# A change to a kernel

A Trainium2 kernel in raw Bass. Each change is traced through the code before it is run; then its result is given, and at the end why.

## The inputs

From the reference program:

~~~python
kernel_name = 'mk_flamingo_gated_d1_seqx_r4_f62d6f'
~~~

The reference program's inputs, by name, type and shape:

~~~text
x: float32 [16, 100, 512]
ctx_2048: float32 [16, 361, 512]
mask_BxS2_bf1: bool [16, 361]
g_xattn: float32 [1]
g_ffn: float32 [1]
L0_xattn_Wq: float32 [512, 512]
L0_xattn_Wk: float32 [512, 128]
L0_xattn_Wv: float32 [512, 128]
L0_xattn_Wo: float32 [512, 512]
L0_ffn_w_gate: float32 [2048, 512]
L0_ffn_w_up: float32 [2048, 512]
L0_ffn_w_down: float32 [512, 2048]
L0_ffn_ln_weight: float32 [2048]
~~~

## The kernel

This version passes the check below. Parts that the changes do not touch are left out, as marked.

~~~python
from contextlib import ExitStack
import concourse.bass as bass
from concourse import mybir
F32 = mybir.dt.float32
F32R = mybir.dt.float32r
BF16 = mybir.dt.bfloat16
U8 = mybir.dt.uint8
U16 = mybir.dt.uint16
ALU = mybir.AluOpType
ACT = mybir.ActivationFunctionType
AX_X = mybir.AxisListType.X
P = 128
B, SQ, D = 16, 100, 512
SK = 361
SKP = SK + 1
CT_BUFS = 3
G, HPG, DH = 4, 4, 32
H = G * HPG
HQ = HPG * SQ
C = D // P
CTW = C * SK + 1
F = 2048
FC = F // P
NJ = F // 512
T = B * SQ
NT, TAIL = T // P, T % P
KT = 121
KT_AT = [0, 120, 240]
KT_USED = [120, 120, 121]
UNITS = len(KT_AT) * G
PAIRS = H // 2
ROWS_S = 3 * DH + 5
ROWS = ROWS_S + 2
XG = 4
WCH = 3 * C
QCH = 1024
QN = WCH * F // QCH
MASKED = float(2 ** 100)
ROUND = float(1.5 * 2 ** 23)
# ... lines 40 to 48 stand in the diff
STORED_K = 2 * SKP * 4
QUANT_BYTES = QCH * 2
NORMALISE_BEHIND = {3: (0, 1), 5: (2,)}
BEHIND = {0: [("t", 2, 4), ("t", 2, 5), ("pv", 2, 0), ("turn", 1, 0), ("t", 2, 6), ("t", 2, 7)],
          1: [("t", 2, 8)],
          2: [("t", 2, 9), ("t", 2, 10)],
          3: [("t", 2, 11), ("pv", 2, 1)],
          4: [("t", 1, 0)],
          5: [("t", 1, 1), ("t", 1, 2), ("pv", 2, 2)],
          6: [("t", 1, 3)],
          7: []}
def flamingo_block(nc, x, ctx_t, mask, gates, wq, wk, wv, wo, w_ffn, ln_w, alibi_q, alibi_k, eye, out):
    base = (nc.sbuf_base + 31) // 32 * 32
    place = [base]
    def at(offset, name, shape, dt):
        return nc.alloc_sbuf_tensor_at(name, shape, dt, offset=offset)
    def size(shape, dt):
        n = 2 if dt == BF16 else 4
        for s in shape[1:]:
            n *= s
        return (n + 31) // 32 * 32
    def new(name, shape, dt):
        t = at(place[0], name, shape, dt)
        place[0] += size(shape, dt)
        return t
    def over(start, *specs):
        got = []
        for name, shape, dt in specs:
            got.append(at(start, name, shape, dt))
            start += size(shape, dt)
        return got, start
    ident = new("ident", [P, P], F32)
    small = new("small", [P, 224], F32)
    ones_keys = new("ones_keys", [P, DH], F32)
    ones_all = new("ones_all", [P, P], F32)
    r_w = place[0]
    w_q = new("w_q", [P, WCH, F], BF16)
    r_o = place[0]
    o_t = new("o_t", [P, HPG, T], F32)
    r_v = place[0]
    v_all = new("v_all", [KT, B, 3 * P], F32)
    r_c = place[0]
    ct = [new(f"ct{i}", [P, CTW], F32) for i in range(CT_BUFS)]
    cth0 = new("cth0", [P, CTW], F32R)
    ctl0 = new("ctl0", [P, CTW], F32R)
    wk_f = new("wk_f", [P, C, P], F32)
    wv_f = new("wv_f", [P, C, P], F32)
    wk_h = new("wk_h", [P, C, P], F32R)
    wk_l = new("wk_l", [P, C, P], F32R)
# ... lines 98 to 101 left out
    qs = [qs_late if i == LATE_SLOT else new(f"qs{i}", [ROWS, G, HQ], F32R) for i in range(SLOTS)]
    ks = [ks_late if i == LATE_SLOT else new(f"ks{i}", [ROWS, G, SKP], F32R) for i in range(SLOTS)]
# ... lines 104 to 106 left out
    cth, ctl = [cth0, cth1], [ctl0, ctl1]
# ... lines 108 to 114 left out
    qhl, e = over(r_o, *((f"qhl{i}", [P, XG, 2, HQ], F32R) for i in range(2)))
    assert e <= r_v
    abs_b = [over(r_o + i * size([P, XG, 2, HQ], F32R), (f"abs_b{i}", [P, F], F32))[0][0] for i in range(2)]
    abs_bufs = [abs_a0, abs_a1, *abs_b]
    (xl0, xl1, xt0), e = over(r_v, ("xl0", [P, C, HQ], F32R), ("xl1", [P, C, HQ], F32R), ("xt0", [SQ, XG, D], F32))
    assert e <= r_c
    (xh0, xt1), r_x = over(r_p, ("xh0", [P, C, HQ], F32R), ("xt1", [SQ, XG, D], F32))
# ... lines 122 to 132 left out
    (aq_f,), e = over(r_x, ("aq_f", [ROWS, G, HQ], F32))
    (mask_u, mask_r), e = over(e, ("mask_u", [B, SK], U8), ("mask_r", [B, SK], F32R))
    assert e <= end_all
    (ak_f,), e = over(r_i, ("ak_f", [ROWS, G, SKP], F32))
    assert e <= r_a
    (wo_f, wo_h, wo_l), e = over(
        r_wo, ("wo_f", [P, HPG, D], F32), ("wo_h", [P, HPG, D], F32R), ("wo_l", [P, HPG, D], F32R))
    assert e <= r_i
    (oh, ol), e = over(r_wo, ("oh", [P, HPG, P], F32R), ("ol", [P, HPG, P], F32R))
# ... lines 142 to 161 left out
    bn6 = [cols(6 * XG) for _ in range(2)]
    mv = [cols(2 * XG) for _ in range(2)]
    var_eps = [cols(XG) for _ in range(2)]
    rstd = [cols(XG) for _ in range(2)]
    w_abs = cols(WCH)
# ... lines 167 to 179 left out
    with ctx:
# ... lines 181 to 188 left out
        const_in = sem("const_in")
# ... lines 190 to 192 left out
        pads_set = sem("pads_set")
        gate_done = sem("gate_done")
        alibi_set = sem("alibi_set")
# ... lines 196 to 201 left out
        x_first = [sem(f"x_first{i}") for i in range(XG)]
        bn_done, mv_done, var_set, rstd_set = sem("bn_done"), sem("mv_done"), sem("var_set"), sem("rstd_set")
        xn_ready, xt_done = sem("xn_ready"), sem("xt_done")
        xh_ready, xl_ready = sem("xh_ready"), sem("xl_ready")
        q_done, qh_ready, ql_ready = sem("q_done"), sem("qh_ready"), sem("ql_ready")
# ... lines 207 to 211 left out
        w_scale_set = sem("w_scale_set")
        quant_loaded = [sem(f"quant_loaded{i}") for i in range(2)]
        quant_step, quant_done = sem("quant_step"), sem("quant_done")
        ct_in = [sem(f"ct_in{i}") for i in range(CT_BUFS)]
        cth_ready, ctl_ready = sem("cth_ready"), sem("ctl_ready")
        k_done, v_done, v_ready = sem("k_done"), sem("v_done"), sem("v_ready")
# ... lines 218 to 244 left out
        def abs_buffer(n):
            return n % 2 if n < ABS_EARLY else 2 + n % 2
        def abs_count(n):
            return (n if n < ABS_EARLY else n - ABS_EARLY) // 2 + 1
# ... lines 249 to 258 left out
        def _(sp):
            def load_x(s):
                if s >= 2:
                    sp.wait_ge(xt_done, (s - 1) * C)
                sp.dma_start(xt[s % 2][:, :, :], x[s * XG:(s + 1) * XG].rearrange("b q d -> q b d")).then_inc(x_in[s % 2], 16)
            for k in range(XG):
                sp.dma_start(xt[0][:, k, :], x[k]).then_inc(x_first[k], 16)
            for dst, src in ((ident[:, :], eye), (gate_in, gates.rearrange("(a n) -> a n", a=1).broadcast_to([P, 2])),
                             (aq_f[96:101, :, :], alibi_q), (ak_f[96:103, :, :], alibi_k), (mask_u[:, :], mask)):
                sp.dma_start(dst, src).then_inc(const_in, 16)
            sp.dma_start(wq_f[:, :, :], wq).then_inc(wq_in, 16)
            load_x(1)
            for dst, src in ((wk_f, wk), (wv_f, wv)):
                for a in range(C):
                    sp.dma_start(dst[32 * a:32 * a + 32, :, :], src[:, a, :].rearrange("(i c) n -> i c n", c=C)).then_inc(wkv_in, 16)
            load_x(2)
            load_x(3)
            sp.wait_ge(mask_set, 1)
            sp.dma_start(m_scratch, mask_r[:, :].bitcast(F32)).then_inc(mask_stored, 16)
            def store_q(s):
                sp.wait_ge(qh_ready, (s + 1) * HPG)
                sp.wait_ge(ql_ready, (s + 1) * HPG)
                for k in range(XG):
                    sp.dma_start(q_scratch[s * XG + k].rearrange("t p n -> p t n"),
                                 qhl[s % 2][:, k, :, :].bitcast(F32)).then_inc(q_stored[s % 2], 16)
            def load_ct(b):
                if b >= CT_BUFS:
                    sp.wait_ge(v_done, b - CT_BUFS + 1)
                    sp.wait_ge(ctl_ready, b - CT_BUFS + 1)
                sp.dma_start(ct[b % CT_BUFS][:, 0:C * SK], ctx_t[b].rearrange("(p c) s -> p (c s)", p=P)).then_inc(ct_in[b % CT_BUFS], 16)
            for s in range(B // XG):
                store_q(s)
                if s == 0:
                    sp.wait_ge(pads_set, 1)
                if s < CT_BUFS:
                    load_ct(s)
            def load_qk(b):
                slot = b % SLOTS
                q, n = q_scratch[b:b + 1], "o t (d g) n -> (o t d) g n"
                for rows, src in ((qs[slot][0:2 * DH], q), (qs[slot][2 * DH:3 * DH], q[:, 0:1])):
                    sp.dma_start(rows.bitcast(F32), src.rearrange(n, g=G)).then_inc(qk_in[slot], 16)
                for third, part in enumerate((0, 0, 1)):
                    sp.dma_start(ks[slot][DH * third:DH * (third + 1)].bitcast(F32),
                                 k_all[:, b, part, :].bitcast(F32)).then_inc(qk_in[slot], 16)
                sp.dma_start(ks[slot][100:101, :, 0:SK].bitcast(F32),
                             m_scratch[b:b + 1].rearrange("(o g) n -> o g n", g=1).broadcast_to([1, G, SK])).then_inc(qk_in[slot], 16)
            for b in range(B):
                if b + CT_BUFS < B:
                    load_ct(b + CT_BUFS)
                if b in QK_STEPS:
                    i = QK_STEPS[b]
                    if i == 0:
                        sp.wait_ge(mask_stored, 16)
                        sp.wait_ge(alibi_set, 6)
                        for k in range(2):
                            sp.wait_ge(q_stored[k], 16 * (B // 2))
                    sp.wait_ge(kl_ready, i + 1)
                    load_qk(i)
            def store_max(b):
                sp.wait_ge(nm_ready, b + 1)
                for part in range(2):
# ... lines 320 to 336 stand in the diff
                    sp.wait_ge(x1_ready, t - 1)
                sp.dma_start(xb[par][0:rows, :], x_rows[bass.ds(t * P, rows)]).then_inc(xb_in[par], 16)
            for b in range(1, B + 1):
                attention_step(b)
                if b == 14:
                    sp.wait_ge(pv_done, 36)
                    load_xb(0, 0)
                    load_xb(1, 1)
            sp.wait_ge(quant_done, QN)
            sp.dma_start(lnw[:, :], ln_w.rearrange("(a n) -> a n", a=1).broadcast_to([P, F])).then_inc(lnw_in, 16)
            def store_out(t, par, rows=P):
                sp.wait_ge(out_ready, t + 1)
                sp.dma_start(out_rows[bass.ds(t * P, rows)], ob[par][0:rows, :]).then_inc(out_stored[par], 16)
            def ffn_step(t, par, turn):
                load_xb(t + 2, par)
                store_out(t, par)
            pairs_loop(sp, 0, 10, ffn_step)
            load_xb(12, 0, TAIL)
            store_out(10, 0)
            store_out(11, 1)
            store_out(12, 0, TAIL)
            sp.wait_ge(out_stored[0], 16 * 7)
            sp.wait_ge(out_stored[1], 16 * 6)
        @block.gpsimd
        def _(pool):
            def passed():
                pool.sem_inc(pool_passed, 1)
            def x_rstd(s, par, turn):
                pool.wait_ge(mv_done, (s + 1) * XG)
                passed()
                nc.gpsimd.tensor_scalar(var_eps[par][0:SQ, :], mv[par][0:SQ, 1:2 * XG:2], LN_EPS, None, ALU.add).then_inc(var_set, 1)
# ... lines 368 to 379 stand in the diff
                buf = quant_in[n % 2][:, :]
                pool.wait_ge(quant_loaded[n % 2], (n // 2 + 1) * 16)
                nc.gpsimd.tensor_scalar(buf, buf, w_scale[:, n // 8:n // 8 + 1], ROUND, ALU.mult, ALU.add).then_inc(quant_step, 1)
                pool.wait_ge(quant_step, n * 2 + 1)
                nc.gpsimd.tensor_scalar(buf, buf, ROUND + 1.0, ROUND - 1.0, ALU.min, ALU.max).then_inc(quant_step, 1)
                pool.wait_ge(quant_step, n * 2 + 2)
                b = min((QUANT_BYTES * (n + 1) - 1) // STORED_K, B - 1)
                pool.wait_ge(qk_in[b % SLOTS], qk_count(b))
                nc.gpsimd.tensor_scalar(w_q[:, n // 2, n % 2 * QCH:(n % 2 + 1) * QCH], buf, -ROUND, 1.0, ALU.add, ALU.mult).then_inc(quant_done, 1)
                if n + 2 < QN:
                    pool.wait_ge(quant_done, n + 1)
# ... lines 391 to 396 stand in the diff
                pool.wait_ge(ln_step, t * 2 + 2)
                passed()
                nc.gpsimd.tensor_scalar(f_ve[0:rows], f_mv[0:rows, 1:2], LN_EPS, None, ALU.add).then_inc(f_rstd_set, 1)
                pool.wait_ge(f_rstd_set, t * 2 + 1)
                nc.gpsimd.tensor_tensor(f_rstd[0:rows], f_ve[0:rows], minus_half[0:rows], ALU.pow).then_inc(f_rstd_set, 1)
            def o_low(t, rows=P):
                pool.wait_ge(oh_ready, t + 1)
                nc.gpsimd.tensor_tensor(ol[:, :, 0:rows], o_t[:, :, bass.ds(t * P, rows)], oh[:, :, 0:rows].bitcast(F32),
                                        ALU.subtract).then_inc(ol_ready, 1)
            def weigh(t, par, blocks, rows=P):
                for j in blocks:
                    if j == 0 and not (isinstance(t, int) and t < 2):
                        pool.wait_ge(y_turned, (t - 1) * 2)
                    pool.wait_ge(h_done, t * NJ + (j + 1))
                    c = slice(512 * j, 512 * j + 512)
                    nc.gpsimd.tensor_tensor(z[par][0:rows, c], h[0:rows, c], lnw[0:rows, c], ALU.mult).then_inc(z_done, 1)
            def rms(t, rows=P):
                pool.wait_ge(rms_sum_set, t + 1)
                passed()
                nc.gpsimd.tensor_scalar(f_var[0:rows], f_cc[0:rows], RMS_EPS, None, ALU.add).then_inc(rms_var_set, 1)
                pool.wait_ge(rms_var_set, t + 1)
                nc.gpsimd.tensor_tensor(f_r[0:rows], f_var[0:rows], minus_half[0:rows], ALU.pow).then_inc(rms_set, 1)
            def keep_x1(t, par, turn, rows=P):
                pool.wait_ge(x1_ready, t + 1)
                if not (isinstance(t, int) and t < 2):
                    pool.wait_ge(out_stored[par], turn * 16)
                passed()
                nc.gpsimd.tensor_copy(ob[par][0:rows, :], x1[par][0:rows, :]).then_inc(x1_kept, 1)
            def ffn_step(t, par, turn, rows=P, ahead=P, ahead2=P):
                weigh(t, par, (0, 1), rows)
                if ahead:
                    ln_rstd(t + 1, ahead)
                weigh(t, par, (2, 3), rows)
                rms(t, rows)
                keep_x1(t, par, turn, rows)
                if ahead2:
                    o_low(t + 2, ahead2)
            o_low(0)
            ln_rstd(0)
            o_low(1)
            pool.wait_ge(lnw_in, 16)
            ffn_steps(pool, ffn_step)
        @block.scalar
        def _(act):
            def copy_high(dst, src, scale=1.0):
                return nc.scalar.activation(dst, src, ACT.Identity, scale=scale)
            def x_high(s):
                for c in range(C):
                    act.wait_ge(xt_done, s * C + (c + 1))
                    if c == 0 and s > 1:
                        act.wait_ge(q_done, (s - 1) * HPG)
                    copy_high(xh[s % 2][:, c, :], bank[c][:, 0:HQ]).then_inc(xh_ready, 1)
            def load_abs(n):
                if n >= 2 and n not in (ABS_EARLY, ABS_EARLY + 1):
                    act.wait_ge(abs_done, n - 1)
                if n in (ABS_EARLY, ABS_EARLY + 1):
                    act.wait_ge(q_stored[n % 2], 16 * (B // 2))
                buf = abs_buffer(n)
                act.dma_start(abs_bufs[buf][:, :], w_ffn[n]).then_inc(abs_loaded[buf], 16)
            def sum_abs(n):
                buf = abs_buffer(n)
                act.wait_ge(abs_loaded[buf], 16 * abs_count(n))
                nc.scalar.activation(abs_bufs[buf][:, :], abs_bufs[buf][:, :], ACT.Abs,
                                     accum_out=w_abs[:, n:n + 1]).then_inc(abs_done, 1)
            def q_high(s, heads):
                for h in heads:
                    act.wait_ge(q_done, s * HPG + (h + 1))
                    if h == 0 and s > 1:
# ... lines 465 to 470 stand in the diff
            act.wait_ge(wkv_in, 32 * C)
            copy_high(wk_h[:, :, :], wk_f[:, :, :]).then_inc(wk_high, 1)
            act.wait_ge(const_in, 80)
            nc.scalar.activation(gate_t, gate_in, ACT.Tanh).then_inc(gate_done, 1)
            load_abs(0)
            load_abs(1)
            for s in range(B // XG):
                q_high(s, (0, 1))
# ... lines 479 to 496 stand in the diff
                act.wait_ge(v_done, b + 1)
                copy_high(v_all[:, b, :], bank[2 + b % 2][0:KT, 0:3 * P]).then_inc(v_ready, 1)
                act.wait_ge(k_done, b + 1)
# ... lines 500 to 510 stand in the diff
                    if j % G == 0 and b > 0:
                        act.wait_ge(pv_done, b * 3 - (2 - j // G))
                    nc.scalar.activation(p_t[:, j, :], bank[j % 2][0:KT, 0:HQ], ACT.Exp).then_inc(exp_done, 1)
            def turned_max(b):
                act.wait_ge(nm_turned, b + 1)
                if b > 0:
                    act.wait_ge(nm_in, b * 32)
                copy_high(nm_t[:, :], wide[1][0:2 * H, 0, 400:400 + SQ]).then_inc(nm_ready, 1)
            def keep_pv(b):
                act.wait_ge(pv_done, b * 3 + 3)
                if b > 0:
                    act.wait_ge(newton_step, b * 2 - 1)
                nc.scalar.activation(sum_kept[:, :], bank[3][:, 0:HQ], ACT.Identity).then_inc(o_copied, 1)
                nc.scalar.activation(o_t[:, :, b * SQ:(b + 1) * SQ], bank[2][:, 0:HQ].rearrange("p (h q) -> p h q", h=HPG),
                                     ACT.Identity).then_inc(o_copied, 1)
            def log_sums(b):
                act.wait_ge(o_copied, b * 2 + 1)
                if not (isinstance(b, int) and b == 0):
                    act.wait_ge(o_ready, b)
                nc.scalar.activation(log_sum[:, :], sum_kept[:, :], ACT.Ln).then_inc(log_ready, 1)
            def inverse_sums(b):
                act.wait_ge(log_ready, b + 1)
                nc.scalar.activation(inv_sum[:, :], log_sum[:, :], ACT.Exp, scale=-1.0).then_inc(inv_ready, 1)
            def o_high(t, rows=P):
                if isinstance(t, int) and t < 2:
                    act.wait_ge(o_ready, 2 if t == 0 else B)
                if not (isinstance(t, int) and t == 0):
                    act.wait_ge(wo_done, t)
                copy_high(oh[:, :, 0:rows], o_t[:, :, bass.ds(t * P, rows)]).then_inc(oh_ready, 1)
            def xq_round(t, rows=P):
                act.wait_ge(scales_ready, t + 1)
                if not (isinstance(t, int) and t == 0):
                    act.wait_ge(xq_turned, t)
                nc.scalar.activation(xq_f[0:rows, :], xd[0:rows, :], ACT.Identity, bias=round_mid[0:rows],
                                     scale=f_s[0:rows]).then_inc(xq_rounded, 1)
            def xq_out(t, rows=P):
                act.wait_ge(xq_turned, t + 1)
                turned = (wide[1][:, 0, :] if isinstance(t, int) and t == 0 else bank[2][:, :]).bitcast(U16)
                nc.scalar.activation(xq[:, :, 0:rows], turned[:, 0:C * P].rearrange("p (c n) -> p c n", c=C)[:, :, 0:rows],
                                     ACT.Identity, bias=minus_mid).then_inc(xq_ready, 1)
            def attention_step(b):
                if b >= 2:
                    exps(b - 2, 4, 5)
                if b >= 3:
                    log_sums(b - 3)
                    inverse_sums(b - 3)
                if 2 <= b <= B:
                    turned_max(b - 1)
                if b == B + 1:
                    xq_round(0)
                if b >= 2:
                    exps(b - 2, 6, 7)
                if b == B + 1:
                    xq_out(0)
                if b >= 2:
                    exps(b - 2, 8, 9, 10, 11)
                if b <= B:
                    exps(b - 1, 0, 1, 2)
                if b >= 2:
                    keep_pv(b - 2)
                if b <= B:
                    exps(b - 1, 3)
            for b in range(B):
                ctx_step(b)
                if b == 12:
# ... lines 576 to 582 stand in the diff
                    act.wait_ge(wo_low, 1)
                    o_high(0)
            log_sums(B - 1)
            inverse_sums(B - 1)
            def silu(t, par, j, rows=P):
                if j == 0:
                    act.wait_ge(c_ready, t * 3 + 1)
                act.wait_ge(gu_done, t * NJ + (j + 1))
                if not (isinstance(t, int) and t == 0 and j < 2):
                    act.wait_ge(h_done, t * NJ + (j - 1))
                nc.scalar.activation(silu_g[j % 2][0:rows, :], wide[j % 2][0:rows, 0, :], ACT.Silu,
                                     scale=f_cg[par][0:rows]).then_inc(silu_done, 1)
            def square(t, n, rows):
                act.wait_ge(h_done, t * NJ + 2 * (n + 1))
                if not (isinstance(t, int) and t == 0 and n == 0):
                    act.wait_ge(sq_done, t * 2 + n)
                if n == 0 and not (isinstance(t, int) and t == 0):
                    act.wait_ge(rms_sum_set, t)
                nc.scalar.activation(sq_junk[0:rows, :], h[0:rows, F // 2 * n:F // 2 * (n + 1)], ACT.Square,
                                     accum_out=f_ssq[0:rows, n:n + 1]).then_inc(sq_done, 1)
            def y_round(t, par, rows=P):
                act.wait_ge(qs_ready, t + 1)
                for n in range(2):
                    half = z[par][0:rows, F // 2 * n:F // 2 * (n + 1)]
                    nc.scalar.activation(half, half, ACT.Identity, bias=round_mid[0:rows],
                                         scale=f_qs[par][0:rows]).then_inc(y_ready, 1)
            def yq_out(t, n, rows=P):
                act.wait_ge(y_turned, t * 2 + (n + 1))
                if n == 0 and not (isinstance(t, int) and t == 0):
                    act.wait_ge(down_done, t)
                nc.scalar.activation(yq[:, 8 * n:8 * n + 8, 0:rows],
                                     bank[2 + n][:, :].bitcast(U16).rearrange("p (c n) -> p c n", c=8)[:, :, 0:rows],
                                     ACT.Identity, bias=minus_mid).then_inc(yq_ready, 1)
            o_high(1)
            nc.scalar.preload_act_table_set("silu_and_others")
            def ffn_step(t, par, turn, rows=P, ahead=P, ahead2=P):
                behind = not (isinstance(t, int) and t == 0)
                silu(t, par, 0, rows)
                silu(t, par, 1, rows)
                if behind:
                    y_round(t - 1, 1 - par)
                square(t, 0, rows)
                silu(t, par, 2, rows)
                if behind:
                    yq_out(t - 1, 0)
                silu(t, par, 3, rows)
                if ahead:
                    xq_round(t + 1, ahead)
                if behind:
                    yq_out(t - 1, 1)
                if ahead:
                    xq_out(t + 1, ahead)
                square(t, 1, rows)
                if ahead2:
                    o_high(t + 2, ahead2)
            ffn_steps(act, ffn_step)
            y_round(12, 0, TAIL)
            yq_out(12, 0, TAIL)
            yq_out(12, 1, TAIL)
        @block.vector
        def _(dve):
            nc.vector.memset(minus_half, -0.5)
            nc.vector.memset(minus_round, -ROUND)
            nc.vector.memset(round_mid, ROUND + MIDDLE)
            nc.vector.memset(minus_mid, -float(MIDDLE))
            nc.vector.memset(ones_all[:, :], 1.0)
            nc.vector.memset(ones_keys[:, :], 1.0).then_inc(consts_set, 1)
            nc.vector.memset(ct[0][:, C * SK:CTW], 0.0)
            nc.vector.memset(ct[1][:, C * SK:CTW], 0.0)
            nc.vector.memset(ct[2][:, C * SK:CTW], 0.0).then_inc(pads_set, 1)
            def stats_x(s, par):
                if s > 0:
                    dve.wait_ge(x_in[par], 16 * ((s + 1) // 2))
                for k in range(XG):
                    if s == 0:
                        dve.wait_ge(x_first[k], 16)
                    nc.vector.bn_stats(bn6[par][0:SQ, 6 * k:6 * k + 6], xt[par][:, k, :]).then_inc(bn_done, 1)
                for k in range(XG):
                    dve.wait_ge(bn_done, XG * s + k + 1)
                    nc.vector.bn_aggr(mv[par][0:SQ, 2 * k:2 * k + 2], bn6[par][0:SQ, 6 * k:6 * k + 6]).then_inc(mv_done, 1)
            def norm_x(s, par):
                dve.wait_ge(rstd_set, s + 1)
                for k in range(XG):
                    nc.vector.tensor_scalar(xt[par][:, k, :], xt[par][:, k, :], mv[par][0:SQ, 2 * k:2 * k + 1],
                                            rstd[par][0:SQ, k:k + 1], ALU.subtract, ALU.mult).then_inc(xn_ready, 1)
            def x_low(s):
                for c in range(C):
                    dve.wait_ge(xh_ready, s * C + c + 1)
                    nc.vector.tensor_tensor(xl[s % 2][:, c, :], bank[c][:, 0:HQ], xh[s % 2][:, c, :].bitcast(F32), ALU.subtract).then_inc(xl_ready, 1)
            def q_low(s, heads):
                for h in heads:
                    dve.wait_ge(qh_ready, s * HPG + h + 1)
                    nc.vector.scalar_tensor_tensor(
# ... lines 676 to 685 stand in the diff
            nc.vector.tensor_tensor(wq_l[:, :, :], wq_f[:, :, :], wq_h[:, :, :].bitcast(F32), ALU.subtract).then_inc(wq_low, 1)
            x_low(0)
            stats_x(1, 1)
            norm_x(1, 1)
            dve.wait_ge(const_in, 80)
            nc.vector.tensor_scalar(mask_r[:, :], mask_u[:, :], -1.0, MASKED, ALU.add, ALU.mult).then_inc(mask_set, 1)
            dve.wait_ge(wk_high, 1)
            nc.vector.tensor_tensor(wk_l[:, :, :], wk_f[:, :, :], wk_h[:, :, :].bitcast(F32), ALU.subtract).then_inc(wk_low, 1)
            for s in range(B // XG):
                q_low(s, (0, 1))
                if s + 1 < B // XG:
                    x_low(s + 1)
                if s + 2 < B // XG:
                    stats_x(s + 2, s % 2)
# ... lines 700 to 708 stand in the diff
                dve.wait_ge(kh_ready, b + 1)
                nc.vector.tensor_tensor(k_all[:, b, 1, :], bank[b % 2][:, 0:SKP], k_all[:, b, 0, :].bitcast(F32), ALU.subtract).then_inc(kl_ready, 1)
            def weight_sums():
                dve.wait_ge(abs_done, WCH)
                nc.vector.tensor_reduce(w_sum, w_abs.rearrange("p (m c) -> p m c", m=3), AX_X, ALU.add).then_inc(wstat, 1)
            def weight_scales():
                dve.wait_ge(w_total, 1)
                nc.vector.tensor_scalar(w_mean, wide[1][:, 1, 400:403], 1.0 / (D * F), Q_EPS, ALU.mult, ALU.max).then_inc(wstat, 1)
                dve.wait_ge(wstat, 2)
                nc.vector.reciprocal(w_scale, w_mean).then_inc(w_scale_set, 1)
                nc.vector.tensor_scalar(w_g, w_mean[:, 0:1], 1.0 / 127.0, None, ALU.mult).then_inc(wstat, 1)
                nc.vector.tensor_scalar(w_u, w_mean[:, 1:2], 1.0 / 127.0, None, ALU.mult).then_inc(wstat, 1)
                dve.wait_ge(gate_done, 1)
                nc.vector.tensor_scalar(w_dg, w_mean[:, 2:3], gate_t[:, 1:2], 1.0 / 127.0, ALU.mult, ALU.mult).then_inc(wstat, 1)
            def largest_scores(b, u):
                dve.wait_ge(s_done, b * PAIRS + (u + 1))
                nc.vector.tensor_reduce(row_max[b % 2][:, 2 * u:2 * u + 2], wide[u % 2][0:SQ, :, 0:SK], AX_X, ALU.max).then_inc(s_maxed, 1)
            def split_max(b):
                dve.wait_ge(s_maxed, b * PAIRS + PAIRS)
                if b > 0:
                    dve.wait_ge(nm_turned, b)
                nc.vector.tensor_scalar(nm_q[:, 0:H], row_max[b % 2][:, :], -1.0, None, ALU.mult).then_inc(nm_split, 1)
                dve.wait_ge(nm_split, b * 2 + 1)
                nc.vector.scalar_tensor_tensor(out=nm_q[:, H:2 * H], in0=row_max[b % 2][:, :], scalar=-1.0,
                                               in1=nm_q[:, 0:H].bitcast(F32), op0=ALU.mult, op1=ALU.subtract).then_inc(nm_split, 1)
            def normalise(b, step):
                if step == 0:
                    dve.wait_ge(inv_ready, b + 1)
                    nc.vector.tensor_tensor(log_sum[:, :], sum_kept[:, :], inv_sum[:, :], ALU.mult).then_inc(newton_step, 1)
                elif step == 1:
                    dve.wait_ge(newton_step, b * 2 + 1)
                    nc.vector.scalar_tensor_tensor(out=log_sum[:, :], in0=log_sum[:, :], scalar=2.0, in1=inv_sum[:, :],
                                                   op0=ALU.subtract, op1=ALU.mult).then_inc(newton_step, 1)
                else:
                    dve.wait_ge(newton_step, b * 2 + 2)
# ... lines 744 to 754 stand in the diff
                        largest_scores(old, u)
                if b == 11:
                    split_max(0)
            split_max(1)
            weight_sums()
            weight_scales()
            for b in range(2, B):
                for u in range(PAIRS):
                    largest_scores(b, u)
                    if b >= 3:
# ... lines 765 to 771 stand in the diff
                r = slice(0, rows)
                dve.wait_ge(wo_done, t + 1)
                dve.wait_ge(xb_in[par], turn * 16 + 16)
                if not (isinstance(t, int) and t < 2):
                    dve.wait_ge(x1_kept, t - 1)
                product = wide[0][:, 0, :] if isinstance(t, int) and t == 0 else bank[0][:, :]
                nc.vector.scalar_tensor_tensor(out=x1[par][r, :], in0=product[r, :], scalar=gate_t[r, 0:1], in1=xb[par][r, :],
                                               op0=ALU.mult, op1=ALU.add).then_inc(x1_ready, 1)
            def x1_stats(t, par, rows=P):
                dve.wait_ge(x1_ready, t + 1)
                nc.vector.bn_stats(f_bn[0:rows], x1[par][0:rows, :]).then_inc(ln_step, 1)
            def x1_mean_var(t, rows=P):
                dve.wait_ge(ln_step, t * 2 + 1)
                dve.sem_inc(dve_passed, 1)
                nc.vector.bn_aggr(f_mv[0:rows], f_bn[0:rows]).then_inc(ln_step, 1)
            def center(t, par, rows=P):
                r = slice(0, rows)
                dve.wait_ge(ln_step, t * 2 + 2)
                if not (isinstance(t, int) and t == 0):
                    dve.wait_ge(xq_rounded, t)
                nc.vector.tensor_scalar(xd[r, :], x1[par][r, :], f_mv[r, 0:1], None, ALU.subtract).then_inc(xd_ready, 1)
            def xd_largest(t, rows=P):
                r = slice(0, rows)
                dve.wait_ge(xd_ready, t + 1)
                nc.vector.tensor_reduce(f_am[r], xd[r, :], AX_X, ALU.max, apply_absolute_value=True).then_inc(scale_step, 1)
            def xq_scales(t, par, rows=P):
                r = slice(0, rows)
                dve.wait_ge(f_rstd_set, t * 2 + 2)
                dve.wait_ge(scale_step, t * 3 + 1)
                nc.vector.tensor_scalar(f_amc[r], f_am[r], f_rstd[r], Q_EPS, ALU.mult, ALU.max).then_inc(scale_step, 1)
                dve.wait_ge(scale_step, t * 3 + 2)
                nc.vector.reciprocal(f_inv[r], f_amc[r]).then_inc(scale_step, 1)
                nc.vector.tensor_scalar(f_cg[par][r], f_amc[r], w_g[r], None, ALU.mult).then_inc(c_ready, 1)
                dve.wait_ge(scale_step, t * 3 + 3)
                nc.vector.tensor_scalar(f_s[r], f_inv[r], f_rstd[r], 127.0, ALU.mult, ALU.mult).then_inc(scales_ready, 1)
            def h_factors(t, par, rows=P):
                r = slice(0, rows)
                nc.vector.tensor_scalar(f_c[par][r], f_amc[r], w_u[r], None, ALU.mult).then_inc(c_ready, 1)
                dve.wait_ge(c_ready, t * 3 + 2)
                nc.vector.tensor_scalar(f_c2[par][r], f_c[par][r], f_c[par][r], 1.0 / F, ALU.mult, ALU.mult).then_inc(c_ready, 1)
            def by_up(t, j, rows=P):
                r = slice(0, rows)
                dve.wait_ge(silu_done, t * NJ + (j + 1))
                if j == 0 and not (isinstance(t, int) and t == 0):
                    dve.wait_ge(z_done, t * NJ)
                    dve.wait_ge(sq_done, t * 2)
                nc.vector.tensor_tensor(h[r, 512 * j:512 * j + 512], silu_g[j % 2][r, :], wide[j % 2][r, 1, :], ALU.mult).then_inc(h_done, 1)
            def largest(t, par, n, rows=P):
                r = slice(0, rows)
# ... lines 821 to 883 left out
        def _(pe):
# ... lines 885 to 892 left out
            def turn_x(s):
                for c in range(C):
                    for k in range(XG):
                        if c == 0:
                            pe.wait_ge(xn_ready, XG * s + k + 1)
# ... lines 898 to 901 left out
            def project_q(s, heads):
# ... lines 903 to 905 left out
                for h in heads:
                    if s > 0:
                        pe.wait_ge(ql_ready, HPG * (s - 1) + h + 1)
                    cs = slice(h * P, (h + 1) * P)
                    three_pass(bank4[h][:, 0:HQ], [((wq_h[:, c, cs], wq_l[:, c, cs]), (xh[s % 2][:, c, :], xl[s % 2][:, c, :]))
                                                   for c in range(C)]).then_inc(q_done, 1)
            pe.wait_ge(const_in, 80)
            turn_x(0)
            for s in range(B // XG):
                project_q(s, (0, 1))
                if s + 1 < B // XG:
                    turn_x(s + 1)
                project_q(s, (2, 3))
            def ctx_step(b):
                tile = ct[b % CT_BUFS]
                pe.wait_ge(ct_in[b % CT_BUFS], 16 * (b // CT_BUFS + 1))
# ... lines 922 to 927 left out
                mm.then_inc(v_done, 1)
                pe.wait_ge(ctl_ready, b + 1)
                if b >= 2:
                    pe.wait_ge(kl_ready, b - 1)
                three_pass(bank[b % 2][:, 0:SKP], [((wk_h[:, c, :], wk_l[:, c, :]),
                                                    (cth[b % 2][:, c * SK:c * SK + SKP], ctl[b % 2][:, c * SK:c * SK + SKP]))
                                                   for c in range(C)]).then_inc(k_done, 1)
# ... lines 935 to 938 left out
            def scores(b, u):
                if u == 0:
                    pe.wait_ge(qk_in[b % SLOTS], qk_count(b))
                if b == 2 and u == 1:
                    pe.wait_ge(w_scale_set, 1)
# ... lines 944 to 947 left out
                for k in range(2):
                    g, h = divmod(2 * u + k, HPG)
                    mm = nc.tensor.matmul(wide[u % 2][0:SQ, k, 0:SKP], qs[b % SLOTS][0:ROWS_S, g, h * SQ:(h + 1) * SQ],
                                          ks[b % SLOTS][0:ROWS_S, g, :], start=True, stop=True)
                mm.then_inc(s_done, 1)
            def scores_t(b, j):
# ... lines 954 to 961 left out
                nc.tensor.matmul(bank[j % 2][0:KT, 0:HQ], ks[b % SLOTS][:, g, KT_AT[kt]:KT_AT[kt] + KT], qs[b % SLOTS][:, g, :],
# ... lines 963 to 978 left out
            def behind(b, u):
                for kind, old, n in BEHIND[u]:
# ... lines 981 to 984 left out
                    elif kind == "pv":
# ... lines 986 to 989 left out
            pe.wait_ge(pads_set, 1)
# ... lines 991 to 1006 left out
            def attention_out(t, rows=P):
# ... lines 1008 to 1014 left out
                three_pass(dst[0:rows, :], [((oh[:, h, 0:rows], ol[:, h, 0:rows]), (wo_h[:, h, :], wo_l[:, h, :]))
                                                for h in range(HPG)]).then_inc(wo_done, 1)
# ... lines 1017 to 1109 left out
    one, none = np.ones_like(keys), np.zeros_like(keys)
    rows_k = np.repeat(np.stack([keys, keys, one, one, none, one, one]), G, 1)
    return rows_q.reshape(5, G, HQ), rows_k.reshape(7, G, SKP), np.eye(P, dtype=np.float32)
def kernel(x, ctx_2048, mask_BxS2_bf1, g_xattn, g_ffn, L0_xattn_Wq, L0_xattn_Wk, L0_xattn_Wv, L0_xattn_Wo,
# ... lines 1114 to 1120 left out
    wq = by_chunk(L0_xattn_Wq).reshape(P, C, G, HPG, DH).transpose(0, 1, 3, 4, 2).reshape(P, C, D)
    wo = np.asarray(L0_xattn_Wo).reshape(G, HPG, DH, D).transpose(0, 2, 1, 3).reshape(P, HPG, D)
# ... lines 1123 to 1142 left out
~~~

## The check

Each version is built for the chip and then run in the instruction-level simulator with its race detector on. The run must end, and the outputs must be finite and agree with the reference within bounds. A version can fail by a data race, a semaphore race, a deadlock, NaN or inf, wrong values, a read of memory that it has not written, or a refusal by the build. The simulator fills memory that was never written with NaN and refuses most reads of bytes that still belong to an earlier tile.

## Change 1, to the kernel above

~~~diff
--- before.py
+++ after.py
@@ -40,9 +40,9 @@
 MIDDLE = 2 ** 14
 LN_EPS, Q_EPS, RMS_EPS = 1e-5, 1e-5, 1e-6
 ABS_EARLY = 4
-ABS_AT = {1: 4, 3: 5, 5: 6, 7: 7, 9: 8, 11: 9, 13: 10, 14: 11}
+ABS_AT = {0: 2, 1: 3, 2: 4, 4: 5, 6: 6, 8: 7, 10: 8, 11: 9, 13: 10, 14: 11}
 SCORES_AT = {8 + i: (i // 4, 2 * (i % 4)) for i in range(8)}
-QK_STEPS = {4: 0, 6: 1, 9: 2}
+QK_STEPS = {5: 0, 9: 1, 13: 2}
 SLOTS = 4
 LATE_SLOT = 3
 STEPS = B + 2
@@ -320,17 +320,20 @@
                     sp.dma_start(qs[b % SLOTS][ROWS_S + part:ROWS_S + part + 1, :, :].bitcast(F32).rearrange("p g (h q) -> p (g h) q", h=HPG),
                                  nm_t[H * part:H * part + H, :].bitcast(F32)).then_inc(nm_in, 16)
             def attention_step(b):
-                store_max(b - 1)
                 if b == 1:
+                    store_max(0)
                     sp.wait_ge(kl_ready, B)
+                    store_max(1)
                     for to, start in ((qs_late[96:101], qs[0][96:101]), (ks_late[96:103], ks[0][96:103])):
                         sp.dma_start(to.bitcast(F32), start.bitcast(F32)).then_inc(qk_in[LATE_SLOT], 16)
                     sp.wait_ge(qk_in[LATE_SLOT], 32)
                     load_qk(LATE_SLOT)
-                elif b < B - 2:
+                elif b > 2:
+                    store_max(b - 1)
+                if 2 <= b < B - 2:
                     sp.wait_ge(st_done, (b - 1) * UNITS)
                     load_qk(b + 2)
-                if b == 2:
+                if b == 8:
                     sp.dma_start(wo_f[:, :, :], wo).then_inc(wo_in, 16)
             def load_xb(t, par, rows=P):
                 if not (isinstance(t, int) and t < 2):
@@ -368,12 +371,17 @@
                 pool.wait_ge(var_set, s + 1)
                 nc.gpsimd.tensor_tensor(rstd[par][0:SQ, :], var_eps[par][0:SQ, :],
                                         minus_half[0:SQ, :].broadcast_to([SQ, XG]), ALU.pow).then_inc(rstd_set, 1)
+            def constant_rows(i):
+                pool.wait_ge(const_in, 80)
+                nc.gpsimd.tensor_copy(qs[i][96:101, :, :], aq_f[96:101, :, :]).then_inc(alibi_set, 1)
+                nc.gpsimd.tensor_copy(ks[i][96:103, :, :], ak_f[96:103, :, :]).then_inc(alibi_set, 1)
             pool.wait_ge(consts_set, 1)
             for s in range(B // XG):
                 x_rstd(s, s % 2, s // 2)
+                if s > 0:
+                    constant_rows(s - 1)
             pool.wait_ge(alibi_set, 6)
-            pool.wait_ge(w_scale_set, 1)
-            pool.wait_ge(q_done, B // XG * HPG)
+            pool.wait_ge(v_done, B - 2)
             def load_quant(n):
                 nc.gpsimd.dma_start(quant_in[n % 2][:, :], w_ffn[n // 2, :, n % 2 * QCH:(n % 2 + 1) * QCH]).then_inc(quant_loaded[n % 2], 16)
             def quantise(n):
@@ -391,6 +399,7 @@
                     load_quant(n + 2)
             load_quant(0)
             load_quant(1)
+            pool.wait_ge(w_scale_set, 1)
             for n in range(QN):
                 quantise(n)
             def ln_rstd(t, rows=P):
@@ -465,6 +474,11 @@
                         act.wait_ge(q_stored[s % 2], 16 * XG * (s // 2))
                     copy_high(qhl[s % 2][:, :, 0, h * SQ:(h + 1) * SQ], bank4[h][:, 0:HQ].rearrange("p (b q) -> p b q", b=XG),
                               scale=float(DH) ** -0.5).then_inc(qh_ready, 1)
+            def split_ctx(b):
+                act.wait_ge(ct_in[b % CT_BUFS], 16 * (b // CT_BUFS + 1))
+                if b >= 2:
+                    act.wait_ge(k_done, b - 1)
+                copy_high(cth[b % 2][:, :], ct[b % CT_BUFS][:, :]).then_inc(cth_ready, 1)
             act.wait_ge(wq_in, 16)
             copy_high(wq_h[:, :, :], wq_f[:, :, :]).then_inc(wq_high, 1)
             x_high(0)
@@ -479,18 +493,15 @@
                 if s + 1 < B // XG:
                     x_high(s + 1)
                 q_high(s, (2, 3))
-                if s > 0:
+                if 0 < s < 3:
                     sum_abs(s - 1)
-                    if s + 1 < ABS_EARLY:
-                        load_abs(s + 1)
-            sum_abs(ABS_EARLY - 1)
-            def split_ctx(b):
-                act.wait_ge(ct_in[b % CT_BUFS], 16 * (b // CT_BUFS + 1))
-                if b >= 2:
-                    act.wait_ge(k_done, b - 1)
-                copy_high(cth[b % 2][:, :], ct[b % CT_BUFS][:, :]).then_inc(cth_ready, 1)
+                    load_abs(s + 1)
+                if s == 2:
+                    nc.scalar.preload_act_table_set("natural_log_exp_and_others")
+                    act.wait_ge(pads_set, 1)
+                    split_ctx(0)
             def ctx_step(b):
-                if b in ABS_AT and ABS_AT[b] + 1 < WCH:
+                if ABS_EARLY <= ABS_AT.get(b, WCH) + 1 < WCH:
                     load_abs(ABS_AT[b] + 1)
                 if b + 1 < B:
                     split_ctx(b + 1)
@@ -500,11 +511,6 @@
                 copy_high(k_all[:, b, 0, :], bank[b % 2][:, 0:SKP]).then_inc(kh_ready, 1)
                 if b in ABS_AT:
                     sum_abs(ABS_AT[b])
-            nc.scalar.preload_act_table_set("natural_log_exp_and_others")
-            act.wait_ge(pads_set, 1)
-            load_abs(ABS_EARLY)
-            split_ctx(0)
-            act.wait_ge(q_done, B // XG * HPG)
             def exps(b, *units):
                 for j in units:
                     act.wait_ge(st_done, b * UNITS + (j + 1))
@@ -576,7 +582,7 @@
                     turned_max(0)
             for b in range(1, STEPS):
                 attention_step(b)
-                if b == 4:
+                if b == 9:
                     act.wait_ge(wo_in, 16)
                     copy_high(wo_h[:, :, :], wo_f[:, :, :]).then_inc(wo_high, 1)
                 if b == B - 2:
@@ -676,10 +682,9 @@
                         out=qhl[s % 2][:, :, 1, h * SQ:(h + 1) * SQ], in0=bank4[h][:, 0:HQ].rearrange("p (b q) -> p b q", b=XG),
                         scalar=float(DH) ** -0.5, in1=qhl[s % 2][:, :, 0, h * SQ:(h + 1) * SQ].bitcast(F32),
                         op0=ALU.mult, op1=ALU.subtract).then_inc(ql_ready, 1)
-            def constant_rows():
-                for i in (0, 1, 2):
-                    nc.vector.tensor_copy(qs[i][96:101, :, :], aq_f[96:101, :, :]).then_inc(alibi_set, 1)
-                    nc.vector.tensor_copy(ks[i][96:103, :, :], ak_f[96:103, :, :]).then_inc(alibi_set, 1)
+            def ctx_low(b):
+                dve.wait_ge(cth_ready, b + 1)
+                nc.vector.tensor_tensor(ctl[b % 2][:, :], ct[b % CT_BUFS][:, :], cth[b % 2][:, :].bitcast(F32), ALU.subtract).then_inc(ctl_ready, 1)
             stats_x(0, 0)
             norm_x(0, 0)
             dve.wait_ge(wq_high, 1)
@@ -700,9 +705,8 @@
                 q_low(s, (2, 3))
                 if s + 2 < B // XG:
                     norm_x(s + 2, s % 2)
-            def ctx_low(b):
-                dve.wait_ge(cth_ready, b + 1)
-                nc.vector.tensor_tensor(ctl[b % 2][:, :], ct[b % CT_BUFS][:, :], cth[b % 2][:, :].bitcast(F32), ALU.subtract).then_inc(ctl_ready, 1)
+                if s == 2:
+                    ctx_low(0)
             def ctx_step(b):
                 if b + 1 < B:
                     ctx_low(b + 1)
@@ -744,11 +748,8 @@
                     o = o_t[:, :, bass.ds(b * SQ, SQ)]
                     nc.vector.scalar_tensor_tensor(out=o, in0=o, scalar=-1.0, in1=log_sum[:, :].rearrange("p (h q) -> p h q", h=HPG),
                                                    op0=ALU.mult, op1=ALU.mult).then_inc(o_ready, 1)
-            ctx_low(0)
             for b in range(B):
                 ctx_step(b)
-                if b == 1:
-                    constant_rows()
                 if b in SCORES_AT:
                     old, first = SCORES_AT[b]
                     for u in range(first, first + 2):
@@ -765,7 +766,7 @@
                         for step in NORMALISE_BEHIND.get(u, ()):
                             normalise(b - 3, step)
                 split_max(b)
-                if b == 5:
+                if b == 10:
                     dve.wait_ge(wo_high, 1)
                     nc.vector.tensor_tensor(wo_l[:, :, :], wo_f[:, :, :], wo_h[:, :, :].bitcast(F32), ALU.subtract).then_inc(wo_low, 1)
             def residual(t, par, turn, rows=P):
~~~

### Trace

1. The hunks in order.
- H1: `ABS_AT` gains chunks 2 and 3 at steps 0 and 1; `QK_STEPS` moves `load_qk` 0, 1, 2 to SP steps 5, 9, 13.
- H2: SP `attention_step`: `store_max(0)` and `store_max(1)` both at `b == 1`, none at `b == 2`; the `wo_f` load moves from b=2 to b=8. Touches `nm_ready`, `nm_in`, `qk_in[3]`, `wo_in`.
- H3: `constant_rows(i)` moves to GpSimd: reads `aq_f`, `ak_f`, writes `qs[i][96:101]`, `ks[i][96:103]`, increments `alibi_set`. The pool waits on `w_scale_set` and `q_done >= 16` are replaced by `v_done >= 14`.
- H4: the pool wait on `w_scale_set` now follows the two `load_quant`.
- H5, H6: `split_ctx(0)` runs at s=2; `sum_abs(2)` and `sum_abs(3)` move into `ctx_step`.
- H7: the ACT block with `load_abs(ABS_EARLY)`, `split_ctx(0)` and `wait_ge(q_done, 16)` is removed.
- H8: the `wo_h` copy moves from b=4 to b=9.
- H9, H10, H11: DVE loses `constant_rows`; `ctx_low(0)` runs at s=2.
- H12: the `wo_l` subtraction moves from b=5 to b=10.

2. Absolute sums. In the s loop, s=1 does `sum_abs(0)`, `load_abs(2)`, and s=2 does `sum_abs(1)`, `load_abs(3)`. In `ctx_step`, b=0 gives 2+1=3, below `ABS_EARLY`, so no load, then `sum_abs(2)`. b=1 gives 4: `load_abs(4)`, then `sum_abs(3)`. b=2 loads 5 and sums 4; b=4 loads 6 and sums 5; b=13 loads 11 and sums 10; b=14 gives 12, no load, and sums 11. A step outside the table gives 13 and loads nothing. All 12 chunks are loaded before they are summed. `load_abs(6)` waits `abs_done >= 5`, and sums 0 to 4 were issued by b=2. `load_abs(4)` waits `q_stored[0] >= 128`; the four `store_q` precede every later SP wait on ACT's context steps, so the wait can be met.

3. Early `split_ctx(0)`: can it close a cycle? ACT at s=2 waits `ct_in[0] >= 16`. SP issues `load_ct(0)` after `store_q(0)`, which needs only `qh_ready`, `ql_ready >= 4`. DVE's `ctx_low(0)` waits `cth_ready >= 1`, which ACT gives after `q_high(2, (2,3))`; that needs `ql_ready` of s=1 and `xl_ready`, all earlier on DVE. No cycle. `cth0` and `ctl0` come from `new`, so they are not laid over phase-one buffers by any printed line.

4. Removed ACT wait `q_done >= 16`. `q_high(3, (2,3))` waits `q_done >= 3*4+4 = 16` before `ctx_step(0)`, so `split_ctx(1)` into `cth1` is still behind the last projection on PE. DVE's `ctx_low(1)` follows `cth_ready >= 2`, which inherits this.

5. GpSimd's new instructions. Operands are SBUF only, as the Trainium skill, "GPSIMD Engine Reference", requires: this engine has no PSUM access. The reads are covered by `wait_ge(const_in, 80)`, five DMAs of 16. `alibi_set` reaches 6 from three calls of two, now from one engine. Readers of the rows: SP waits `alibi_set >= 6` at i=0, before `load_qk(0)`, and PE reaches them through `qk_in`. Whether the builder accepts a GpSimd copy into an `F32R` tile: the Trainium skill does not say.

6. The time of those writes. Before, `constant_rows` ran on DVE at context step 1, after `q_low(3)`, so after every projection. Now `constant_rows(0)` runs after `x_rstd(1)`, ordered behind `mv_done >= 8`; `constant_rows(2)` behind `mv_done >= 16`. Do `qs[0..2]`, `ks[0..2]` share bytes with a phase-one buffer? They come from `new`, but this kernel lays buffers over such regions: `(xh0, xt1), r_x = over(r_p, ...)` and `aq_f` at `r_x`. `xh0` spans partitions 96 to 102 and is read by `project_q(2)`. Where `r_p`, `r_i`, `xh1` and `wq_f`, `wq_h`, `wq_l` lie is in lines 98 to 132, left out. The unchanged `load_qk` is held until `q_stored` is complete, which also guards `q_scratch` and so does not decide the question.

7. `load_quant(0)` and `load_quant(1)` now wait `alibi_set >= 6` and `v_done >= 14`, not `w_scale_set`. `w_scale_set` implied `abs_done >= 12`, and sat after DVE's whole context loop, so after `kl_ready = 16` was issued. `v_done >= 14` implies that PE finished V for b=13, and that SP's `ct` loads up to 13 landed. It leaves unordered, among others: `sum_abs(10)` and `sum_abs(11)` on `abs_b`, `ct` slots 2 and 0 (b=14, 15), `cth`, `ctl`, `wk_h`, `wv_f`. If `quant_in` lies over any of these, the DMA writes race. `abs_a0` and `abs_a1` are safe: their last use is `sum_abs(3)` at ACT step 1, and `v_done >= 14` follows PE's wait on `kl_ready` for far later steps. `aq_f` and `ak_f` are safe by `alibi_set >= 6`, and the kept waits point at buffers of that kind. The `quant_in` allocation is left out. `quantise` still reads `w_scale` behind its wait.

8. `store_max` order. Calls are 0, 1 at b=1, then 2 to 15 for b=3 to 16: all sixteen, once each. `store_max(1)` waits `nm_ready >= 2`, which ACT gives in `attention_step(2)`, after `exps(0, 0..5)`. These need `st_done >= 6` for batch 0. By `BEHIND`, `("t", 1, 0..3)` come after all the scores of batch 1, and `("t", 2, 4)`, `("t", 2, 5)`, then `("turn", 1, 0)` behind `scores(2, 0)`. `scores(2, 0)` needs `qk_in[2]`, loaded at SP step 13, earlier than `store_max(1)`. Slot 3 is first needed by `scores(3, 0)`, after that turn. `nm_turned >= 2` needs `split_max(1)`, which precedes `weight_sums` on DVE. `nm_in >= 32` comes from `store_max(0)`. The wait is met without slot 3.

9. `QK_STEPS`. `load_qk(0)` at step 5 follows `load_ct(8)`, which waits `v_done >= 6`; PE needs it at `SCORES_AT[8]`. `load_qk(1)` at step 9 follows `load_ct(12)` (`v_done >= 10`) and is needed at step 12. Step 13 has no `load_ct` and waits `kl_ready >= 3`. Each load is issued before its user can block its precondition.

10. `nm_in` counts. Each `store_max(b)` waits for `turned_max(b)`, which waits `nm_in >= 32b`, so one pair is in flight at a time. Slot reuse: `load_qk(4)` at b=2 still waits `st_done >= 12`.

11. The `wo` chain. SP loads at b=8 after `st_done >= 84`, later than before (`st_done >= 12`), so any overlay under `wo_f` is freer. ACT waits `wo_in` after step 9; SP's b=8 needs `nm_ready >= 8`, given at ACT step 8. DVE waits `wo_high` after `split_max(10)`; ACT's step 9 needs `o_ready >= 6`, from `normalise(5)` at DVE b=8, and `nm_turned >= 9`, from `split_max(8)`. ACT waits `wo_low` only at b=14. The chain closes.

12. Weighing. No printed line shows a deadlock or a miscounted semaphore. Two accesses lose ordering: the early GpSimd row writes of step 6 and the early `quant_in` loads of step 7, both decided by allocations left out; a fault there would appear as a data race. On the printed lines the riskiest new access is `load_quant(0)`, held by `pool.wait_ge(v_done, B - 2)` together with `pool.wait_ge(alibi_set, 6)`. The forecast is a narrow pass, with a data race as the next most likely outcome.

Verdict before the run: it passes the check (chance of passing: 52 in 100).

### Result

The version failed with a data race.

~~~text
RaceCondition: Serialization hazard (Pool instruction with Q7 core 6 reading SBUF partitions 96-111 then Pool instruction with Q7 core 0 reading SBUF partitions 96-111): the earlier instruction is Pool instruction #9 and engine Pool is only synchronized with Pool instructions through #8 when the current instruction issues; two Q7 cores both reading, or both writing, the same 16 SBUF partitions at the same time can corrupt data and hang the Pool engine (seen on trn2 hardware). Make the Pool engine wait for the earlier instruction's completion before it issues the current one.
Earlier instruction:
I-465 :  PL TensorTensor wait:S[var_set]>=2 out=[dt.float32@small_50_set+84:[[224, 100], [1, 4]]] in=[dt.float32@small_50_set+76:[[224, 100], [1, 4]], dt.float32@small_50_set+4:[[224, 100], [0, 4]]] op=AluOpType.pow  update:S[rstd_set]++1
Current instruction:
I-467 :  PL TensorCopy wait:S[const_in]>=80 out=[dt.float32r@qs0_69_set+153600:[[1600, 5], [1, 1600]]] in=[dt.float32@aq_f_101_set+153600:[[1600, 5], [1, 1600]]]  update:S[alibi_set]++1
~~~

## Trying a fix

The message pairs Pool instruction #9, the `pow` of `x_rstd(1)` (I-465), with the first copy of `constant_rows(0)` (I-467). The `pow` starts at partition 0 over 100 partitions, so its core 6 handles 96-99; the copy starts at partition 96, so its core 0 reads there. `wait_ge(var_set, 2)` covers only #8, and `const_in` orders neither against Pool. H3's calls to `constant_rows(s - 1)` put the copy directly behind the `pow`. Its completion is `rstd_set >= i + 2`. The same slip stands in reverse: the copies of `constant_rows(0)` and `constant_rows(1)` precede `x_rstd(2)` and `x_rstd(3)`, held only by `mv_done`. Waits at both ends of `constant_rows` supply both orders and keep the copies on Pool; the two copies share start partition 96.

~~~diff
--- before.py
+++ after.py
@@ -374,6 +374,8 @@
             def constant_rows(i):
                 pool.wait_ge(const_in, 80)
+                pool.wait_ge(rstd_set, i + 2)
                 nc.gpsimd.tensor_copy(qs[i][96:101, :, :], aq_f[96:101, :, :]).then_inc(alibi_set, 1)
                 nc.gpsimd.tensor_copy(ks[i][96:103, :, :], ak_f[96:103, :, :]).then_inc(alibi_set, 1)
+                pool.wait_ge(alibi_set, i * 2 + 2)
             pool.wait_ge(consts_set, 1)
             for s in range(B // XG):
~~~

At `i = s - 1`, `rstd_set` reaches `i + 2` exactly when the `pow` of `x_rstd(s)` completes, and `alibi_set` reaches `2 * i + 2` when both copies complete, so every change of start partition is fenced. Both counts come from instructions already issued on Pool, so no cycle arises. The main risk is a fault hidden so far: the early row writes or the early `quant_in` loads may overlap buffers whose placement is left out. A pass is somewhat more likely. Chance of passing: 64 in 100.

The patched version passed the check.

The run confirms that the two waits clear the reported race and that no further fault shows; the patched version was not run on a chip. The patch cures the fault: each wait is for the completion of a Pool instruction. It gives up the overlap of the copies with the `pow` before them and the `x_rstd` after them. The closing wait was not tested alone, and at `i = 2` it repeats `pool.wait_ge(alibi_set, 6)`.

## Why change 1 failed

The rule comes from the message: two Q7 cores must not both read, or both write, the same 16 partitions at once, though the instructions share no bytes. Before the change VectorE made these copies, so no Pool copy stood beside `x_rstd`. The Trainium skill, "GPSIMD Engine Reference", says consecutive Pool instructions are no barrier between cores. Whether the cores meet on a chip depends on timing, and this version was not run on one.

The trace in hindsight. Step 5 went wrong. It settled the copies' inputs with "The reads are covered by `wait_ge(const_in, 80)`", then followed only readers on SP and PE. It did not ask whether instructions touching different tensors on the Pool queue need ordering, though the page it cited warns that Pool order is no barrier. Step 6 named the neighbour, saying that `constant_rows(0)` "runs after `x_rstd(1)`", but took issue order for enough and looked only for shared bytes.

Step 12's "Two accesses lose ordering" therefore missed the deciding third. The suspicions of steps 6 and 7 were not the cause: the patched version passes and keeps the early row writes and `pool.wait_ge(v_done, B - 2)`.

To carry over. When an instruction moves onto GpSimd, compare its partition range and start partition with the Pool instructions before and after it. Where both read, or both write, in one 16-partition group and their starts give that group to different cores, look for a wait on the earlier one's completion semaphore, even if they share no bytes.
